# A change to a kernel

A Trainium2 kernel in raw Bass. Each change is traced through the code before it is run; then its result is given, and at the end why.

## The inputs

From the reference program:

~~~python
kernel_name = 'mk_gnn_resnorm_d2_gnn_r8_e5a633'
~~~

The reference program's inputs, by name, type and shape:

~~~text
x: float32 [6250, 256]
src: int32 [100000]
dst: int32 [100000]
L0_gnn_weight: float32 [512, 256]
L0_gnn_bias: float32 [256]
L1_gnn_W_gc: float32 [256, 256]
L1_gnn_b_gc: float32 [256]
L1_gnn_W_res: float32 [256, 256]
L1_gnn_b_res: float32 [256]
L1_gnn_Wg: float32 [256, 64]
L1_gnn_bg: float32 [64]
L1_gnn_w1: float32 [64, 256, 512]
L1_gnn_b1: float32 [64, 512]
L1_gnn_w2: float32 [64, 512, 256]
L1_gnn_b2: float32 [64, 256]
L1_gnn_gamma: float32 [256]
L1_gnn_beta: float32 [256]
~~~

## The kernel

This version passes the check below. Parts that the changes do not touch are left out, as marked.

~~~python
from contextlib import ExitStack
import concourse.bass as bass
from concourse import mybir
F32 = mybir.dt.float32
BF16 = mybir.dt.bfloat16
I32 = mybir.dt.int32
I16 = mybir.dt.int16
U8 = mybir.dt.uint8
F16 = mybir.dt.float16
U32 = mybir.dt.uint32
ALU = mybir.AluOpType
ACT = mybir.ActivationFunctionType
AX = mybir.AxisListType.X
P = 128
QUAD = 4
ROW = QUAD * P
WIN = 128
SUB = 32
GROUP = 8
WINS = GROUP // QUAD
# ... lines 21 to 23 left out
TABS = 3
PANEL_TILES = ((8, 9), (4, 21), (2, 74))
GROUP_PANELS = ((1, 1, 6),) * 9 + ((0, 2, 6), (0, 4, 4)) * 2
WINDOW = 4
# ... lines 28 to 33 left out
BANK_ROWS = 2
NORM_BANKS = 2
RING = 8
# ... lines 37 to 78 left out
def gnn_kernel(nc, x, src, dst, w0, bias0, w_gc, b_gc, w_res, b_res, w_gate, b_gate,
# ... lines 80 to 83 left out
    DC = D // P
    HC = H // P
    NT = -(-N // P)
    LAST = N - (NT - 1) * P
    NWIN = -(-EDGES // (2 * GROUP * P)) * 2 * WINS
    ET = QUAD * NWIN
    IT = ET // (2 * GROUP)
    assert IT == NT and NT % 2 == 1 and NT % SEVEN == 0 and D == 2 * P and NE <= P
    TD, groups = dense_plan()
    ST = (ET - TD) // GROUP
    ND = len(groups)
    assert ST * GROUP + TD == ET and WINDOW * (ND + 1) < ST and NT <= ST and ST % 2 == 0
    QROW0 = TD // QUAD
    CODES = SPAN * NT
    HALVES = ((0, SPLIT), (SPLIT, NT))
    BY_DVE = 4
    SLICES = DC * NT
    units_at = [[] for _ in range(ST)]
    slices_at = [(0, 0, 0)] * ST
    for w, units in enumerate(groups):
        for u, unit in enumerate(units):
            units_at[WINDOW * w + u * WINDOW // len(units)].append((w,) + unit)
        for k in range(WINDOW):
            slices_at[WINDOW * (w + 1) + k] = (w, SLICES * k // WINDOW, SLICES * (k + 1) // WINDOW)
    first_unit, first_panel, first_code = [], [], []
    u = p = 0
    for units in units_at:
        first_unit.append(u)
        first_panel.append(p)
        u += len(units)
        p += sum(last for unit in units for _, _, _, _, last in unit[2])
    NU, NPAN = u, p
    panels_by = [PANELS * (w + 1) for w in range(ND)]
    assert NU * QUAD == TD and NPAN == PANELS * ND
    def panel_adds(st):
        w, k = st // WINDOW - 2, st % WINDOW
        return [(w, ADDS * k + j) for j in range(ADDS)] if 0 <= w < ND and ADDS * k < PANELS else []
    acc_sparse, acc_dense, acc_final = [], [], []
    a = 0
    for L in range(2):
        a += 1
        acc_sparse.append([])
        acc_dense.append([])
        for st in range(ST + 2):
            if st > 1:
                a += WINS
                acc_sparse[L].append(a)
            a += len(panel_adds(st))
            if len(acc_dense[L]) == st // WINDOW - 2 and st % WINDOW == PANELS // ADDS - 1:
                acc_dense[L].append(a)
# ... lines 134 to 139 stand in the diff
    CH = -(-NWIN // P)
    LASTROWS = NWIN - (CH - 1) * P
    ACCW = NT * P + WIN - 16
    assert ACCW >= N + WIN and ACCW >= NT * P
    ASSIGN = 2 * N
    YROWS = 2 * NT * P
    TURNS = -(-NT // 4)
    SLOTS = NE * CAP
    MAXBLK = NE + ASSIGN // P
    BL = -(-(MAXBLK + 8) // 8) * 8
    h_d = nc.dram_tensor("h_scratch", (NT * P, D), F32).ap()
    x2_d = nc.dram_tensor("x2_scratch", (NT * P, D), F32).ap()
    y_d = nc.dram_tensor("y_scratch", (YROWS, D), F32).ap()
    y01_d = nc.dram_tensor("y01_scratch", (NT * P, D), F32).ap()
    slot_d = nc.dram_tensor("slot_scratch", (SLOTS + P, 1), I32).ap()
    with ExitStack() as ctx:
        def sb(name, shape, dt):
            return ctx.enter_context(nc.sbuf_tensor(name, shape, dt))
        def sem(name):
            return ctx.enter_context(nc.semaphore(name))
        acc = sb("acc", [P, DC, ACCW], F32)
        X = sb("X", [P, NT, D], F32)
        Y = sb("Y", [P, NT, D], F32)
        idx_t = sb("idx_t", [P, ET], I32)
        rel_t = sb("rel_t", [P, ET - TD], BF16)
        code_t = sb("code_t", [P, TD], F32)
        codes3 = sb("codes", [P, 3, CODES], BF16)
        iota_code = sb("iota_code", [P, CODES], F16)
        far_t = sb("far_t", [P, ET], I16)
        lohi_t = sb("lohi_t", [P, 4, ET], U8)
        win_row = sb("win_row", [1, NWIN - QROW0 + NPAN], I32)
        gath = sb("gath", [P, 2, GROUP, D], F32)
        sums_work = sb("sums_work", [P, 2 * GROUP * WIN], F32)
        oh_lo = sb("oh_lo", [P, TABS, 2, 4, P], BF16)
        oh_hi = sb("oh_hi", [P, TABS, 2, 4, NT], BF16)
        xT = sb("xT", [P, DC, P], F32)
        w0_s = sb("w0_s", [P, 2 * DC, D], F32)
# ... lines 177 to 190 stand in the diff
        shift_at = sb("shift_at", [P, NWIN - QROW0], F32)
        part_col = sb("part_col", [P, 1], F32)
        ones_f = sb("ones_f", [P, P], F32)
# ... lines 194 to 202 stand in the diff
        codes = [codes3[:, k, :] for k in range(3)] + [
            w0_s[:, DC:2 * DC, :].rearrange("p c n -> p (c n)")[:, 0:CODES // 2].bitcast(BF16)]
        RC = len(codes)
        cols = CH * ROW
        srcI, dstI = (yflat[:, k * cols:(k + 1) * cols].bitcast(I32) for k in range(2))
        srcF, dstF = (yflat[:, k * cols:(k + 1) * cols] for k in range(2, 4))
        srcT, dstT, relT, maskT, hiT, tmpT, srcN, dstN = (
            yflat[:, 4 * cols + k * ET:4 * cols + (k + 1) * ET] for k in range(8))
        rows = yflat[0:1, 4 * cols + 8 * ET:]
        at_row = [0]
        def row_of(n):
            at_row[0] += n
            return rows[:, at_row[0] - n:at_row[0]]
        tile_min, row_min = row_of(ET), row_of(NWIN)
        pair_min, two_min = row_of(PANEL_TILES[0][1]), row_of(PANEL_TILES[2][1])
        base_row = row_of(ET)
        off_row = tile_min[:, TD:ET]
        assert 4 * cols + 8 * ET + at_row[0] <= NT * D
        wmin = small[:, 0:QUAD * CH]
        onehot = sums_work[:, 0:2 * GROUP * SUB].rearrange("p (b k w) -> p b k w", b=2, k=GROUP)
        at_work = 2 * GROUP * SUB
        part_s = sums_work[:, at_work:at_work + 2 * WINS * D].rearrange("p (b q d) -> p b q d", b=2, q=WINS)
        at_work += 2 * WINS * D
        shift_s = sums_work[:, at_work:at_work + 2 * WINS * WIN].rearrange("p (b q w) -> p b q w", b=2, q=WINS)
        assert at_work + 2 * WINS * WIN <= 2 * GROUP * WIN
        gflat = gath[:, :, :, :].rearrange("p a k d -> p (a k d)")
        aflat = acc[:, :, :].rearrange("p c n -> p (c n)")
        at = [0]
        def carve(flat, n, pattern=None, dt=F32, **dims):
            a = flat[:, at[0]:at[0] + n]
            at[0] += n
            if dt is not F32:
                a = a.bitcast(dt)
            return a.rearrange(pattern, **dims) if pattern else a
        sums_s = carve(gflat, 2 * D, "p (b c n) -> p b c n", b=2, c=DC)
        blk_e, blk_s, blk_new = (gflat[0:1, 2 * D + k * BL:2 * D + (k + 1) * BL].bitcast(I32) for k in range(3))
        assert 3 * BL <= 2 * D + 2 * D
        x2_s = carve(gflat, 2 * D, "p (b d) -> p b d", b=2)
        junk = carve(gflat, 2 * D, "p (b d) -> p b d", b=2)
        stats = carve(gflat, 6 * NT, "p (t s) -> p t s", s=6)
        row_t = carve(gflat, 8 * NT, "p (k t) -> p k t", k=8)
        SS, RN, SUM, DIFF, VAR, RSTD, NMR, T0 = range(8)
        assert at[0] <= 2 * GROUP * D
# ... lines 246 to 251 left out
        assert at[0] <= 2 * GROUP * D - PAIR
        slot_flat = [sums_work[:, GROUP * WIN * h:GROUP * WIN * (h + 1)] for h in range(2)] + [
            w0_s[:, :, :].rearrange("p c n -> p (c n)"), gflat[:, 2 * GROUP * D - PAIR:2 * GROUP * D]]
# ... lines 255 to 262 left out
        both = carve(gflat, G * NE // 2, "p (t e) -> p t e", t=G, dt=BF16)
        before = carve(gflat, NE // 2, dt=BF16)
# ... lines 265 to 270 left out
        pick = oh_lo[:, :, :, :, :].rearrange("p a s t n -> p (a s t n)").bitcast(F32)[:, 0:2 * G * NE] \
# ... lines 272 to 283 left out
        assert at[0] <= 2 * GROUP * D
# ... lines 285 to 304 left out
        at[0] = GROUP * D
# ... lines 306 to 342 left out
        hist_done = sem("hist_done")
        acc_step = sem("acc_step")
        gath_full = [sem(f"gath_full{k}") for k in range(2 * GROUP)]
# ... lines 346 to 442 left out
        def bcast(vec, n=P):
            return vec.rearrange("(a n) -> a n", a=1).to_broadcast([n, vec.shape[0]])
        def load_w2(eng, e, b, cond=None):
            eng.dma_start(w2_s[:, b, :, :], w2[ds(e, 1), :, :].rearrange(
                "a (c p) d -> p (a c) d", p=P), cond=cond).then_inc(w2_full[b], 16)
            eng.dma_start(b2_s[:, b, :], b2[ds(e, 1), :].to_broadcast([P, D]), cond=cond
# ... lines 449 to 575 left out
        def _(pool):
# ... lines 577 to 582 left out
            pool.iota(iota_lo[:, :], pattern=[[1, P]], base=0, channel_multiplier=0,
                      allow_small_or_imprecise_dtypes=True).then_inc(const_set, 1)
            pool.iota(iota_code[:, :], pattern=[[1, CODES]], base=0, channel_multiplier=0,
# ... lines 586 to 595 left out
            def layer(L, table):
                for t in range(ET - TD):
                    half, k = t // GROUP % 2, t % GROUP
                    if k % 2 == 0:
                        wait_count(pool, pairs_done, ((ET - TD) * L + t) // 2 - GROUP + 1)
# ... lines 601 to 603 left out
                    ).then_inc(gath_full[half * GROUP + k], 16)
            def far_gathers(L, table):
                pool.wait_ge(acc_step, acc_final[L])
# ... lines 607 to 618 left out
            def stage(_, tiles):
                for i in tiles:
                    pool.tensor_tensor(X[:, ds(i, 1), :], X[:, ds(i, 1), :], bias_s[:, :].unsqueeze(1), ALU.add
# ... lines 622 to 685 left out
        def _(act):
# ... lines 687 to 711 left out
            def keep_part(L, st):
                g = ST * L + st
                act.wait_ge(pairs_done, GROUP // 2 * (g + 1))
# ... lines 715 to 717 left out
            def clear_sums(cols):
                n = cols.stop - cols.start if isinstance(cols, slice) else 2 * P
                return act.activation(acc[:, :, cols], small[:, 12:13].unsqueeze(2).to_broadcast([P, DC, n]), ACT.Copy)
            act.wait_ge(fill_set, 2)
            clear_sums(slice(0, ACCW)).then_inc(acc_step, 1)
            for st in range(ST):
                if st < NT:
                    act.dma_start(y_d[2 * P * st:2 * P * (st + 1), :].rearrange("(p r) d -> p r d", p=P),
                                  zero_s[:, :].unsqueeze(1).to_broadcast([P, 2, D])).then_inc(y_cleared, 16)
# ... lines 727 to 735 left out
            act.activation(rdeg[:, RS_IN, :], rdeg[:, R_IN, :], ACT.Sqrt)
            act.activation(rdeg[:, RS_OUT, :], rdeg[:, TMP, :], ACT.Sqrt).then_inc(sqrt_done, 1)
# ... lines 738 to 742 left out
            def square(_, tiles):
# ... lines 744 to 752 left out
                else:
                    clear_sums(slice(P * tiles[0], ACCW)).then_inc(acc_step, 1)
# ... lines 755 to 772 left out
            for st in range(ST):
# ... lines 774 to 804 left out
            for i in range(NT):
                last = act.activation(X[:, i, :], X[:, i, :], ACT.Copy, scale=rdeg[:, SQ_OUT, i:i + 1])
# ... lines 807 to 846 left out
            def norm_rows(g):
                act.wait_ge(norm_known, g + 1)
                for i, n in norm_groups[g]:
                    bank = banks[i // BANK_ROWS % RING]
                    for k in range(n):
                        last = act.activation(X[:, i + k, :], bank[:, k * D:(k + 1) * D], ACT.Identity,
# ... lines 853 to 866 left out
        def _(pe):
# ... lines 868 to 875 left out
                                        ident[0:m, 0:m])
                last.then_inc(tabs_turned, 1)
            pe.wait_ge(tabs_made, 3)
            for c in range(CH):
                for h in range(QUAD):
                    last = pe.transpose(banks[c][0:1, h * P:(h + 1) * P], wmin[:, QUAD * c + h:QUAD * c + h + 1],
                                        ident[:, :])
            last.then_inc(wmin_turned, 1)
            pe.wait_ge(base_made, 1)
            pe.matmul(banks[2][:, 0:512], ones_f[0:1, :], base_row[:, 0:512], start=True, stop=True)
            pe.matmul(banks[3][:, 0:ET - 512], ones_f[0:1, :], base_row[:, 512:ET], start=True, stop=True
                      ).then_inc(base_spread, 1)
            pe.matmul(banks[0][:, 0:ET - TD], ones_f[0:1, :], off_row, start=True, stop=True
                      ).then_inc(base_spread, 1)
            pe.wait_ge(tabs_made, 4)
            pe.matmul(banks[1][0:1, 0:1], small[:, 9:10], ones_f[:, 0:1], start=True, stop=True
                      ).then_inc(flag_summed, 1)
            pe.wait_ge(win_set, 1)
            pe.wait_ge(tabs_done, 2 * CH)
            pe.wait_ge(weights_in, 3 * 16)
            def sums(L, st):
                g = ST * L + st
                half = st % 2
                pe.wait_ge(onehot_ready, g + 1)
                wait_count(pe, part_ready, g)
                for k in range(GROUP):
                    q, t = k // QUAD, k % QUAD
                    pe.wait_ge(gath_full[half * GROUP + k], 16 * (g // 2 + 1))
                    last = pe.matmul(PARTB[SUB * t:SUB * (t + 1), q * D:(q + 1) * D], onehot[:, half, k, :],
                                     gath[:, half, k, :], start=True, stop=True)
                    if k % 2 == 1:
                        last.then_inc(pairs_done, 1)
            def shift(L, st):
                g = ST * L + st
                pe.wait_ge(shift_ready, g + 1)
                pe.wait_ge(part_ready, g + 1)
                if st > 0:
                    pe.wait_ge(acc_step, acc_sparse[L][st - 1])
                for q in range(WINS):
                    for c in range(DC):
                        last = pe.matmul(SHIFTB[:, (q * DC + c) * WIN:(q * DC + c + 1) * WIN],
# ... lines 917 to 928 stand in the diff
                w, lo, hi = slices_at[st]
                for j in range(max(a, lo), min(b, hi)):
                    c, h = j // NT, j % NT
                    if j == 0:
                        pe.wait_ge(evac_done, 2 * (NPAN * L + panels_by[w]))
                        if w > 1:
                            pe.wait_ge(acc_step, acc_dense[L][w - 2])
                        if L == 0 and w == 0:
                            for k in range(SEVEN):
                                pe.wait_ge(x_in[k], 16 if k < SEVEN - 1 else 32)
                    last = pe.matmul(DB[w % 2][:, c * P:(c + 1) * P], X[:, h, c * P:(c + 1) * P], panel[:, w % 2, h, :],
                                     start=(h == 0), stop=(h == NT - 1))
                    if j == SLICES - 1:
                        last.then_inc(dense_done, 1)
            def build(L, n, p, e, part):
                _, offset, tiles, first, last_part = part
                for k in range(tiles):
                    t = offset + k
                    pe.wait_ge(code_ready, n + t + 1)
                    halves_free = [max(2 * p + h + 1 - len(BB[L]), 2 * NPAN * L) for h in range(2)]
                    if k == 0 and first:
                        wait_count(pe, evac_done, halves_free[0])
                    start, stop = first and k == 0, last_part and k == tiles - 1
                    code = codes[(n + t) % RC]
                    (a0, a1), (b0, b1) = HALVES
                    pe.matmul(half_bank(L, p, 0)[:, 0:SPAN * (a1 - a0)], oh_lo[:, e % TABS, 0, t, :], code[:, SPAN * a0:SPAN * a1],
                              start=start, stop=stop)
                    if k == 0 and first:
                        wait_count(pe, evac_done, halves_free[1])
                    pe.matmul(half_bank(L, p, 1)[:, 0:SPAN * (b1 - b0)], oh_lo[:, e % TABS, 0, t, :], code[:, SPAN * b0:SPAN * b1],
                              start=start, stop=stop).then_inc(code_done, 1)
            def turn_x(L, i):
                if L == 0 and i % SEVEN == 0:
                    pe.wait_ge(x_in[i // SEVEN], 32 if i == NT - SEVEN else 16)
                wait_count(pe, prep_done, NT * L + i)
                for c in range(DC):
                    last = pe.transpose(TB[:, c * P:(c + 1) * P], X[:, i, c * P:(c + 1) * P], ident[:, :])
                last.then_inc(x_turned, 1)
            def prep(L, i):
                pe.wait_ge(xT_ready, NT * L + i + 1)
                for c in range(DC):
                    last = pe.matmul(MB[:, 0:D], xT[:, c, :], w0_s[:, c, :], start=(c == 0), stop=(c == DC - 1))
                last.then_inc(prep_mm, 1)
            def step(L, st):
# ... lines 973 to 979 stand in the diff
                lo, hi = slices_at[st][1:]
                chunks = 1 + sum(len(unit[2]) for unit in units_at[st])
                k = 1
                dense(L, st, lo, lo + (hi - lo) // chunks)
                if st > 0:
                    shift(L, st - 1)
                for _, _, unit_parts in units_at[st]:
                    pe.wait_ge(hist_ready, e + 1)
                    for part in unit_parts:
                        build(L, n, p, e, part)
                        p += part[4]
# ... lines 991 to 1004 stand in the diff
            for st in range(ST):
                step(0, st)
            shift(0, ST - 1)
            def far_sums(L):
                pe.wait_ge(acc_step, acc_final[L])
                beyond = pe.value_load(flag_s[0:1, 0:1], min_val=0, max_val=ET * P)
                with pe.If(beyond > 0):
                    with pe.Fori(0, ET) as t:
                        spaced_wait(pe, far_gath[L], 16 * (t + 1))
                        with pe.Fori(0, NFAR) as w:
                            pe.wait_ge(far_ready[L], NFAR * t + w + 1)
                            for c in range(DC):
                                last = pe.matmul(FARB[c][:, 0:FARW], far_rows[:, c * P:(c + 1) * P], far_onehot,
                                                 start=True, stop=True)
                            last.then_inc(far_mm[L], 1)
            def product(L, w, c0):
                def body(pair, tiles):
                    for b, i in enumerate(tiles):
                        pe.wait_ge(sums_staged[b], L * ((NT + 1 - b) // 2) + pair + 1)
                        wait_count(pe, x2_ready if L else sums_used, i - 1)
                        for c in range(DC):
                            last = pe.matmul(banks[b][:, 0:D], sums_s[:, b, c, :], w[:, c0 + c, :],
                                             start=(c == 0), stop=(c == DC - 1))
                        last.then_inc(sums_mm, 1)
                return body
            far_sums(0)
            pe.wait_ge(sums_final, 1)
            pe.wait_ge(weights0b_in, 16)
            in_pairs(pe, NT, product(0, w0_s, DC))
            pe.wait_ge(acc_step, acc_final[0] + 1)
            pe.wait_ge(sums_used, NT)
            pe.wait_ge(weights1_in, 16)
            pe.wait_ge(h_by_dve, BY_DVE * NG7)
            pe.wait_ge(h_by_act, (SEVEN - BY_DVE) * NG7)
            for st in range(ST):
                step(1, st)
            shift(1, ST - 1)
            far_sums(1)
            pe.wait_ge(sums_final, 2)
            pe.wait_ge(route_const, 10)
# ... lines 1045 to 1062 left out
            def ranks(g, half):
# ... lines 1064 to 1066 left out
                pe.matmul(o, ones_b, before.unsqueeze(1).to_broadcast([P, G, NE]), start=True, stop=False)
                for t in range(G - 1):
                    pe.matmul(o[:, t + 1:G, :], ones_b, both[:, t:t + 1, :].to_broadcast([P, G - 1 - t, NE]),
# ... lines 1070 to 1170 left out
        def _(dve):
            steps = [0]
            def link(ins):
                steps[0] += 1
                ins.then_inc(dve_step, 1)
                dve.wait_ge(dve_step, steps[0])
# ... lines 1177 to 1204 left out
            for mins, m in ((pair_min, 8), (b_min, 4), (c_min, 2)):
                n = mins.shape[1]
                last = v.tensor_copy(base_row[:, at_tile:at_tile + m * n].rearrange("p (q h) -> p q h", h=m),
                                     mins.unsqueeze(2).to_broadcast([1, n, m]))
                at_tile += m * n
            link(v.tensor_copy(base_row[:, TD:ET], tile_min[:, TD:ET]))
            last = v.tensor_tensor(off_row.rearrange("p (q h) -> p q h", h=QUAD),
                                   off_row.rearrange("p (q h) -> p q h", h=QUAD),
                                   q_min.unsqueeze(2).to_broadcast([1, NWIN - QROW0, QUAD]), ALU.subtract)
            link(last)
            dve.sem_inc(base_made, 1)
            at_win = 0
            for mins in (q_min, pair_min, b_min, c_min):
                n = mins.shape[1]
                last = v.tensor_copy(win_row[:, at_win:at_win + n], mins)
                at_win += n
            dve.wait_ge(tabs_done, 2 * CH)
            v.tensor_copy(srcN.bitcast(I32), srcT)
            link(v.tensor_copy(dstN.bitcast(I32), dstT))
            dve.wait_ge(base_spread, 2)
            for j in range(QUAD):
                at = slice(SUB * j, SUB * (j + 1))
                v.tensor_scalar(shift_at[at, :], banks[0][at, 0:ET - TD].rearrange("p (q h) -> p h q", h=QUAD)[:, j, :],
                                part_col[at, 0:1], float(-SUB * j), ALU.add, ALU.add)
            v.tensor_tensor(relT[:, 0:512], dstT[:, 0:512], banks[2][:, 0:512], ALU.subtract)
            link(v.tensor_tensor(relT[:, 512:ET], dstT[:, 512:ET], banks[3][:, 0:ET - 512], ALU.subtract))
            v.tensor_scalar(hiT.bitcast(I32), srcN.bitcast(I32), 7, None, ALU.arith_shift_right)
            v.tensor_copy(rel_t[:, :], relT[:, TD:ET])
            v.tensor_scalar(maskT[:, 0:TD], relT[:, 0:TD], float(SPAN), None, ALU.is_ge)
            link(v.tensor_tensor(tmpT[:, TD:ET], relT[:, TD:ET], banks[0][:, 0:ET - TD], ALU.add))
            link(v.tensor_scalar(tmpT[:, TD:ET], tmpT[:, TD:ET], float(WIN), None, ALU.is_ge))
            link(v.scalar_tensor_tensor(maskT[:, TD:ET], relT[:, TD:ET], float(SUB), tmpT[:, TD:ET],
                                        ALU.is_ge, ALU.max))
            link(v.tensor_copy(tmpT[:, 0:TD], hiT[:, 0:TD].bitcast(I32)))
            link(v.scalar_tensor_tensor(code_t[:, :], tmpT[:, 0:TD], float(SPAN), relT[:, 0:TD], ALU.mult, ALU.add))
            link(v.scalar_tensor_tensor(code_t[:, :], maskT[:, 0:TD], float(PAD), code_t[:, :], ALU.mult, ALU.add))
            v.scalar_tensor_tensor(relT, dstT, 1.0, maskT, ALU.add, ALU.mult)
            link(v.scalar_tensor_tensor(tmpT, dstT, float(N), maskT, ALU.is_lt, ALU.mult))
            v.tensor_scalar(far_t[:, :], relT, -1.0, None, ALU.add)
            link(v.tensor_reduce(small[:, 9:10], tmpT, AX, ALU.add))
            dve.sem_inc(tabs_made, 1)
            v.tensor_copy(lohi_t[:, 1, :], hiT.bitcast(I32))
            link(v.tensor_scalar(srcN.bitcast(I32), srcN.bitcast(I32), P - 1, None, ALU.bitwise_and))
            v.tensor_copy(lohi_t[:, 0, :], srcN.bitcast(I32))
            link(v.tensor_scalar(hiT.bitcast(I32), dstN.bitcast(I32), 7, None, ALU.arith_shift_right))
            v.tensor_copy(lohi_t[:, 3, :], hiT.bitcast(I32))
# ... lines 1251 to 1256 stand in the diff
            dve.wait_ge(const_set, 6)
            def one_hots(L, st):
# ... lines 1259 to 1266 stand in the diff
                g = ST * L + st
                wait_count(dve, shift_done, g - 1)
                for q in range(WINS):
                    last = v.tensor_scalar(shift_s[:, st % 2, q, :], iota_code[:, 0:WIN],
                                           shift_at[:, WINS * st + q:WINS * st + q + 1], None, ALU.is_equal)
                last.then_inc(shift_ready, 1)
# ... lines 1273 to 1279 stand in the diff
                            ALU.is_equal)
                last.then_inc(hist_ready, 1)
            def src_one_hots(u, t):
                e = HU + u
                if u < TABS:
                    dve.wait_ge(hist_done, HU)
                else:
                    dve.wait_ge(code_done, TD + QUAD * (u - TABS + 1))
                v.tensor_tensor(oh_lo[:, e % TABS, 0, :, :], iota_lo[:, :].unsqueeze(1).to_broadcast([P, QUAD, P]),
                                lohi_t[:, 0, t:t + QUAD].unsqueeze(2).to_broadcast([P, QUAD, P]), ALU.is_equal
                                ).then_inc(hist_ready, 1)
            def code_one_hots(L, u, t):
                for k in range(QUAD):
                    n = TD * L + QUAD * u + k
                    wait_count(dve, code_done, n + 1 - RC)
                    v.tensor_scalar(codes[n % RC], iota_code[:, :], code_t[:, t + k:t + k + 1], None, ALU.is_equal
                                    ).then_inc(code_ready, 1)
            added = [0]
            def add_windows(L, st):
                dve.wait_ge(shift_done, ST * L + st + 1)
                first = [dve.value_load(win_row[0:1, WINS * st + q:WINS * st + q + 1], min_val=0, max_val=N - 1)
                         for q in range(WINS)]
                for q in range(WINS):
                    dve.wait_ge(acc_step, added[0])
                    a = acc[:, :, bass.ds(first[q], WIN)]
                    v.tensor_tensor(a, a, SHIFTB[:, q * DC * WIN:(q + 1) * DC * WIN].rearrange(
                        "p (c w) -> p c w", c=DC), ALU.add).then_inc(acc_step, 1)
                    added[0] += 1
            def panel_row(t):
                at_row = NWIN - QROW0
                for m, n in PANEL_TILES:
                    if t < m * n:
                        return at_row + t // m
                    t -= m * n
                    at_row += n
            def first_tile(w, slot):
                return [t + part[1] for t, unit_parts in groups[w] for part in unit_parts
                        if part[0] == slot and part[3]][0]
            def add_panels(L, st):
                rows = [panel_row(first_tile(w, slot)) for w, slot in panel_adds(st)]
                first = [dve.value_load(win_row[0:1, r:r + 1], min_val=0, max_val=N - 1) for r in rows]
                for (w, slot), at_dst in zip(panel_adds(st), first):
                    dve.wait_ge(dense_done, ND * L + w + 1)
                    dve.wait_ge(acc_step, added[0])
                    a = acc[:, :, bass.ds(at_dst, SPAN)]
                    v.tensor_tensor(a, a, DB[w % 2][:, 0:DC * P].rearrange("p (c n) -> p c n", c=DC)
                                    [:, :, SPAN * slot:SPAN * (slot + 1)], ALU.add).then_inc(acc_step, 1)
                    added[0] += 1
            def step0(st):
                e = hist_first[st]
                u = first_unit[st]
                if st > 1:
                    add_windows(0, st - 2)
                degree_one_hots(e, TD + GROUP * st)
                for _, t, _ in units_at[st][0:1]:
                    code_one_hots(0, u, t)
                one_hots(0, st)
                for _, t, _ in units_at[st][0:1]:
                    degree_one_hots(e + 1, t)
                shifts(0, st)
                add_panels(0, st)
                for _, t, _ in units_at[st][1:]:
                    code_one_hots(0, u + 1, t)
                    degree_one_hots(e + 2, t)
                degree_one_hots(e + 1 + len(units_at[st]), TD + GROUP * st + QUAD)
            added[0] += 1
            for st in range(ST):
                step0(st)
            add_windows(0, ST - 2)
            add_windows(0, ST - 1)
            def far_windows(L):
                dve.wait_ge(acc_step, acc_final[L])
                beyond = dve.value_load(flag_s[0:1, 0:1], min_val=0, max_val=ET * P)
                with dve.If(beyond > 0):
                    dve.wait_ge(far_const, L + 1)
                    with dve.Fori(0, ET) as t:
                        v.tensor_copy(far_idx, idx_t[:, bass.ds(t, 1)])
                        v.tensor_copy(far_dst, far_t[:, bass.ds(t, 1)]).then_inc(far_step[L], 1)
                        spaced_wait(dve, far_step[L], (NFAR + 1) * t + 1)
                        dve.sem_inc(far_taken[L], 1)
                        with dve.Fori(0, NFAR) as w:
                            v.tensor_scalar(far_onehot, iota_far, far_dst, None, ALU.is_equal
                                            ).then_inc(far_ready[L], 1)
                            dve.wait_ge(far_mm[L], NFAR * t + w + 1)
                            v.tensor_scalar(far_dst, far_dst, float(-FARW), None, ALU.add)
                            for c in range(DC):
                                a = acc[:, c, bass.ds(FARW * w, FARW)]
                                last = v.tensor_tensor(a, a, FARB[c][:, 0:FARW], ALU.add)
                            last.then_inc(far_step[L], 1)
                            spaced_wait(dve, far_step[L], (NFAR + 1) * t + w + 2)
# ... lines 1370 to 1377 stand in the diff
            dve.wait_ge(y_back, 16 * SEVEN)
            def combine(_, tiles):
                for b, i in enumerate(tiles):
                    dve.wait_ge(sums_mm, i + 1)
                    yi = Y[:, ds(i, 1), :].rearrange("p a d -> p (a d)")
                    v.scalar_tensor_tensor(yi, banks[b][:, 0:D], rdeg[:, R_IN, ds(i, 1)], yi, ALU.mult, ALU.add
                                           ).then_inc(sums_used, 1)
            def residual(tiles):
                for b, i in enumerate(tiles):
                    spaced_wait(dve, x_biased, i + 1)
                    xi = X[:, ds(i, 1), :].rearrange("p a d -> p (a d)")
                    v.scalar_tensor_tensor(xi, Y[:, ds(i, 1), :].rearrange("p a d -> p (a d)"),
                                           row_t[:, RN, ds(i, 1)], xi, ALU.mult, ALU.add).then_inc(raw_ready, 1)
                for b, i in enumerate(tiles):
                    spaced_wait(dve, raw_ready, i + 1)
                    v.bn_stats(stats[:, ds(i, 1), :].rearrange("p a s -> p (a s)"),
                               X[:, ds(i, 1), :].rearrange("p a d -> p (a d)")).then_inc(stats_done, 1)
            def norms(s, n):
                spaced_wait(dve, norms_done, s + 1)
                rn = row_t[:, RN, ds(2 * G * s, n)]
                v.reciprocal(rn, rn).then_inc(norms_ready, 1)
                spaced_wait(dve, norms_ready, s + 1)
            def combine_and_finish(s, groups):
                n = G * len(groups)
                for q in range(0, n, 2):
                    combine(q, [2 * G * s + t for t in (q, q + 1) if t < n])
                    if not (isinstance(s, int) and s == 0):
                        if q == 0:
                            norms(s - 1, 2 * G)
                        residual([2 * G * (s - 1) + q, 2 * G * (s - 1) + q + 1])
            in_pairs(dve, NG7, combine_and_finish)
            left = NG7 // 2
            for i in range(2 * G * (left - 1) + G + 1, 2 * G * left, 2):
                residual([i, i + 1])
            norms(left, G)
            residual(list(range(2 * G * left, NT)))
            dve.wait_ge(stats_done, NT)
            def row_norm(roots):
                me, ve, mo, vo = (stats[:, :, k] for k in (1, 2, 4, 5))
                v.tensor_tensor(row_t[:, SUM, :], me, mo, ALU.add)
                v.tensor_tensor(row_t[:, VAR, :], ve, vo, ALU.add)
                link(v.tensor_tensor(row_t[:, DIFF, :], me, mo, ALU.subtract))
                link(v.tensor_tensor(row_t[:, DIFF, :], row_t[:, DIFF, :], row_t[:, DIFF, :], ALU.mult))
                link(v.scalar_tensor_tensor(row_t[:, VAR, :], row_t[:, DIFF, :], D / 4.0, row_t[:, VAR, :],
                                            ALU.mult, ALU.add))
                link(v.tensor_scalar(row_t[:, VAR, :], row_t[:, VAR, :], 1.0 / D, LN_EPS, ALU.mult, ALU.add))
# ... lines 1424 to 1426 left out
                link(v.scalar_tensor_tensor(row_t[:, NMR, :], row_t[:, SUM, :], -0.5, row_t[:, RSTD, :],
                                            ALU.mult, ALU.mult))
            row_norm(2)
            v.tensor_tensor(row_t[:, RSTD, :], row_t[:, RSTD, :], rdeg[:, RS_OUT, :], ALU.mult)
            v.tensor_tensor(row_t[:, NMR, :], row_t[:, NMR, :], rdeg[:, RS_OUT, :], ALU.mult)
            link(v.reciprocal(rdeg[:, SQ_OUT, :], rdeg[:, RS_OUT, :]))
            dve.sem_inc(scales_made, 1)
            def norm_x(_, tiles):
                for i in tiles[:BY_DVE]:
                    xi = X[:, ds(i, 1), :].rearrange("p a d -> p (a d)")
                    v.tensor_scalar(xi, xi, row_t[:, RSTD, ds(i, 1)], row_t[:, NMR, ds(i, 1)], ALU.mult, ALU.add
# ... lines 1438 to 1440 left out
            link(v.tensor_tensor(bias_s[:, :], bias_s[:, :], bias2_s[:, :], ALU.add))
            def add_bias(i):
                dve.wait_ge(prep_mm, NT + i + 1)
                dve.wait_ge(ys_stored, 16 * (NT + i))
                v.scalar_tensor_tensor(ys[:, :], MB[:, 0:D], rdeg[:, SQ_OUT, i:i + 1], bias_s[:, :], ALU.mult, ALU.add
# ... lines 1446 to 1465 left out
            for st in range(ST):
                step1(st)
            add_windows(1, ST - 2)
            add_windows(1, ST - 1)
# ... lines 1470 to 1473 left out
            def make_x2(tiles):
                for b, i in enumerate(tiles):
# ... lines 1476 to 1478 left out
                    v.scalar_tensor_tensor(x2_s[:, b, :], banks[b][:, 0:D], rdeg[:, RS_IN, ds(i, 1)],
                                           Y[:, ds(i, 1), :].rearrange("p a d -> p (a d)"), ALU.mult, ALU.add
# ... lines 1481 to 1484 left out
            def choose(g, half):
                dve.wait_ge(logit_mm, G * (g + 1))
                step(g, 1, v.tensor_tensor(
                    logit, banks[4 + half][:, 0:G * NE].rearrange("p (t e) -> p t e", t=G),
                    bg_s[:, :].unsqueeze(1).to_broadcast([P, G, NE]), ALU.add), spaced=True)
# ... lines 1490 to 1495 left out
            def mark(g):
                step(g, 4, v.tensor_copy(top2f.rearrange("p (t k) -> p t k", k=2), top8i[:, :, 0:2]))
                step(g, 5, v.tensor_tensor(pick.rearrange("p t k e -> p (t k) e"),
                                           iota_e.unsqueeze(1).to_broadcast([P, 2 * G, NE]),
                                           top2f.unsqueeze(2).to_broadcast([P, 2 * G, NE]), ALU.is_equal))
                v.tensor_copy(vals_t[:, ds(G * g, G), :], top8[:, :, 0:2])
                if isinstance(g, int) and g == NG7 - 1:
                    v.tensor_tensor(both[:, 0:G - 1, :], pick[:, 0:G - 1, 0, :], pick[:, 0:G - 1, 1, :], ALU.add)
                    step(g, 6, v.memset(both[:, G - 1, :], 0.0))
                    step(g, 7, v.tensor_tensor(both[0:LAST, G - 1, :], pick[0:LAST, G - 1, 0, :],
                                               pick[0:LAST, G - 1, 1, :], ALU.add))
                else:
                    dve.sem_inc(route_step, 1)
                    step(g, 7, v.tensor_tensor(both, pick[:, :, 0, :], pick[:, :, 1, :], ALU.add))
                dve.sem_inc(both_ready, 1)
            def place(s, g, half):
                dve.wait_ge(rank_mm, g + 1)
                o = banks[6 + half][:, 0:G * NE].rearrange("p (t e) -> p t e", t=G)
                for k in range(2):
                    last = v.tensor_tensor(prod[:, :, k, :], pick[:, :, k, :], o, ALU.mult)
                step(g, 8, last)
                step(g, 9, v.tensor_reduce(rank, prod.rearrange("p t k e -> p (t k) e"), AX, ALU.add))
                v.tensor_reduce(both_sum, both.rearrange("p t e -> p e t"), AX, ALU.add)
                v.scalar_tensor_tensor(slotf, top2f, float(CAP), rank, ALU.mult, ALU.add)
                step(g, 10, v.tensor_scalar(overf, rank, float(CAP), float(OVER), ALU.is_ge, ALU.mult))
                step(g, 11, v.tensor_tensor(before, before, both_sum, ALU.add))
                spaced_wait(dve, slots_stored[half], 32 * G * s)
                v.tensor_copy(ids_s[:, half, :, :], ids_t[:, ds(G * g, G), :]).then_inc(route_step, 1)
                step(g, 13, v.tensor_tensor(slot_s[:, half, :, :].rearrange("p t k -> p (t k)"), slotf, overf,
                                            ALU.add))
# ... lines 1526 to 1552 left out
            link(v.tensor_scalar(cnt[0:NE, 0:1], banks[4][0:NE, 0:1], float(CAP), float(P - 1), ALU.min, ALU.add))
# ... lines 1554 to 1566 left out
            link(v.tensor_scalar(blk_row[0:1, 0, :], ex, float(CAP), None, ALU.mult))
            link(v.tensor_tensor(blk_row[0:1, 1, :], iota_b[0:1, :], pre, ALU.subtract))
            link(v.scalar_tensor_tensor(blk_row[0:1, 2, :], blk_row[0:1, 1, :], float(P), blk_row[0:1, 0, :],
                                        ALU.mult, ALU.add))
# ... lines 1571 to 1576 left out
            link(v.tensor_tensor(blk_new[:, 2:BL], blk_row[0:1, 1, 2:BL], blk_row[0:1, 0, 2:BL], ALU.mult))
            link(v.tensor_scalar(cnt[0:1, 4:5], banks[2][0:1, 0:1], 3.0, 1.0, ALU.max, ALU.add))
# ... lines 1579 to 1582 left out
            link(v.tensor_scalar(vals_t[:, :, 0:1], vals_t[:, :, 1:2], 1.0, None, ALU.add))
            link(v.reciprocal(vals_t[:, :, 0:1], vals_t[:, :, 0:1]))
            link(v.tensor_tensor(vals_t[:, :, 1:2], vals_t[:, :, 1:2], vals_t[:, :, 0:1], ALU.mult))
            pairs = dve.value_load(blk_n[0:1, 0:1], min_val=2, max_val=(BL - 8) // 2)
            def row_ids(blk, n_before, b):
                dve.wait_ge(bid_full[b], 16 * (n_before + 1))
                spaced_wait(dve, xg_turned, blk - 1)
                v.tensor_scalar(tmp_s[:, 0:1], bids_all[:, ds(blk, 1)], float(N), float(-N), ALU.is_ge, ALU.mult
                                ).then_inc(gid_step, 1)
                spaced_wait(dve, gid_step, 3 * blk + 1)
                v.tensor_tensor(tmp_s[:, 1:2], bids_all[:, ds(blk, 1)], tmp_s[:, 0:1], ALU.add).then_inc(gid_step, 1)
# ... lines 1594 to 1604 left out
            def blocks(j):
                for b in range(2):
# ... lines 1607 to 1613 left out
                    v.tensor_tensor(yo_s[:, b, :], banks[6 + b][:, 0:D], b2_s[:, b, :], ALU.add
# ... lines 1615 to 1624 left out
            def add_experts(u):
                i, n = pair_units[u]
                dve.wait_ge(y_full[u % PAIR_SLOTS], 32 * (u // PAIR_SLOTS + 1))
                for k, before_it, done in ((0, None, ya_added), (1, ya_added, yb_added)):
                    for t in range(n):
# ... lines 1630 to 1632 left out
                        v.scalar_tensor_tensor(yi, y01_s[u % PAIR_SLOTS][:, k, t, :], vals_t[:, i + t, k:k + 1],
                                               yi, ALU.mult, ALU.add).then_inc(done, 1)
# ... lines 1635 to 1651 left out
            link(v.tensor_scalar(root_c, col_stat[:, :, 1], BN_EPS, None, ALU.add))
# ... lines 1653 to 1656 left out
            link(v.tensor_tensor(scale_c, root_c, gamma_c, ALU.mult))
            link(v.tensor_tensor(shift_c, col_stat[:, :, 0], scale_c, ALU.mult))
# ... lines 1659 to 1671 left out
            def row_scales(g):
# ... lines 1673 to 1676 left out
                link(v.scalar_tensor_tensor(row_t[:, NMR, i:i + n], row_stat[:, i:i + n, 0], -1.0, rstd,
                                            ALU.mult, ALU.mult))
# ... lines 1679 to 1706 left out
~~~

## The check

Each version is built for the chip and then run in the instruction-level simulator with its race detector on. The run must end, and the outputs must be finite and agree with the reference within bounds. A version can fail by a data race, a semaphore race, a deadlock, NaN or inf, wrong values, a read of memory that it has not written, or a refusal by the build. The simulator fills memory that was never written with NaN and refuses most reads of bytes that still belong to an earlier tile.

## Change 1, to the kernel above

~~~diff
--- before.py
+++ after.py
@@ -134,6 +134,9 @@
         acc_final.append(a)
     hist_first = [sum(WINS + len(units_at[k]) for k in range(st)) for st in range(ST)]
     HU = WINS * ST + NU
+    last_even = max(st for st in range(ST) if st // WINDOW % 2)
+    hist_last = [hist_first[last_even + 1] - 1 if last_even + 1 < ST else HU - 1,
+                 HU - 1 if (ST - 1) // WINDOW % 2 == 0 else hist_first[(ST - 1) // WINDOW * WINDOW] - 1]
     FULL = EDGES // ROW
     REST = EDGES - FULL * ROW
     NG7 = NT // SEVEN
@@ -177,14 +180,13 @@
         wg_s = sb("wg_s", [P, DC, NE], F32)
         ident = sb("ident", [P, P], F32)
         iota_lo = sb("iota_lo", [P, P], BF16)
-        iota_hi = iota_code[:, 0:NT]
         bias_s = sb("bias_s", [P, D], F32)
         bias2_s = sb("bias2_s", [P, D], F32)
         ys = bias2_s
         zero_s = bias_s
         bg_s = sb("bg_s", [P, NE], F32)
         rdeg = sb("rdeg", [P, 6, NT], F32)
-        DEG_IN, DEG_OUT, R_IN, RS_IN, RS_OUT, TMP = range(6)
+        DEG_OUT, DEG_IN, R_IN, RS_IN, RS_OUT, TMP = range(6)
         SQ_OUT = TMP
         flag_s = sb("flag_s", [1, 1], I32)
         small = sb("small", [P, 16], F32)
@@ -194,9 +196,11 @@
         blk_n = sb("blk_n", [1, 1], I32)
         banks = [ctx.enter_context(nc.psum_tensor(f"bank{i}", [P, 512], F32)) for i in range(8)]
         PARTB, SHIFTB = banks[0], banks[1]
-        HISTB = [banks[2][:, NT * k:NT * (k + 1)] for k in range(2)]
+        row_lo = banks[2][:, 0:P]
+        row_hi, row_sub = row_lo[:, 0:NT], row_lo[:, 0:SUB]
         TB, MB = banks[3][:, 0:D], banks[3][:, D:2 * D]
         DB = banks[4:6]
+        HISTB = [bank[:, DC * P:DC * P + 2 * NT].rearrange("p (s n) -> p s n", s=2) for bank in DB]
         BB = [[banks[k] for k in ks] for ks in ((6, 7), (6, 7, 2))]
         yflat = Y[:, :, :].rearrange("p t d -> p (t d)")
         panel = yflat.rearrange("p (b h n) -> p b h n", b=2, h=NT)
@@ -917,12 +921,15 @@
                                          part_s[:, st % 2, q, c * P:(c + 1) * P], shift_s[:, st % 2, q, :],
                                          start=True, stop=True)
                 last.then_inc(shift_done, 1)
-            def degrees(e):
-                b = e % TABS
+            def degrees(e, st):
+                b, k = e % TABS, (st // WINDOW + 1) % 2
+                if st % WINDOW == 0 and st >= 3 * WINDOW and e == hist_first[st]:
+                    pe.wait_ge(acc_step, acc_dense[0][st // WINDOW - 3])
                 for t in range(QUAD):
                     for s in range(2):
-                        last = pe.matmul(HISTB[s], oh_lo[:, b, s, t, :], oh_hi[:, b, s, t, :],
-                                         start=(e + s + t == 0), stop=(e == HU - 1 and t == QUAD - 1),
+                        last = pe.matmul(HISTB[k][:, s, :], oh_lo[:, b, s, t, :], oh_hi[:, b, s, t, :],
+                                         start=(t == 0 and e in (hist_first[0], hist_first[WINDOW])),
+                                         stop=(t == QUAD - 1 and e in (hist_last[0], hist_last[1])),
                                          skip_group_check=True)
                 last.then_inc(hist_done, 1)
             def dense(L, st, a, b):
@@ -973,7 +980,7 @@
                 e = hist_first[st] if L == 0 else HU + first_unit[st]
                 if L == 0:
                     pe.wait_ge(hist_ready, e + 1)
-                    degrees(e)
+                    degrees(e, st)
                     e += 1
                 n = TD * L + QUAD * first_unit[st]
                 p = NPAN * L + first_panel[st]
@@ -991,14 +998,14 @@
                         dense(L, st, lo + (hi - lo) * k // chunks, lo + (hi - lo) * (k + 1) // chunks)
                         k += 1
                     if L == 0:
-                        degrees(e)
+                        degrees(e, st)
                     n += QUAD
                     e += 1
                 if st < NT:
                     turn_x(L, st)
                 if L == 0:
                     pe.wait_ge(hist_ready, e + 1)
-                    degrees(e)
+                    degrees(e, st)
                 sums(L, st)
                 if st < NT:
                     prep(L, st)
@@ -1251,6 +1258,7 @@
             link(v.tensor_scalar(dstN.bitcast(I32), dstN.bitcast(I32), P - 1, None, ALU.bitwise_and))
             link(v.tensor_copy(lohi_t[:, 2, :], dstN.bitcast(I32)))
             dve.wait_ge(flag_summed, 1)
+            v.tensor_copy(row_lo, iota_lo[:, :])
             link(v.tensor_copy(flag_s[:, :], banks[1][0:1, 0:1]))
             dve.sem_inc(win_set, 1)
             dve.wait_ge(weights_in, 3 * 16)
@@ -1259,8 +1267,9 @@
                 g = ST * L + st
                 if g >= 2:
                     dve.wait_ge(pairs_done, GROUP // 2 * (g - 1))
+                ascending = iota_code[:, 0:SUB] if L else row_sub
                 v.tensor_tensor(onehot[:, st % 2, :, :],
-                                iota_code[:, 0:SUB].unsqueeze(1).to_broadcast([P, GROUP, SUB]),
+                                ascending.unsqueeze(1).to_broadcast([P, GROUP, SUB]),
                                 rel_t[:, GROUP * st:GROUP * (st + 1)].unsqueeze(2)
                                 .to_broadcast([P, GROUP, SUB]), ALU.is_equal).then_inc(onehot_ready, 1)
             def shifts(L, st):
@@ -1273,7 +1282,7 @@
             def degree_one_hots(e, t):
                 wait_count(dve, hist_done, e - TABS + 1)
                 for s in range(2):
-                    for o, io, w, part in ((oh_lo, iota_lo[:, :], P, 0), (oh_hi, iota_hi, NT, 1)):
+                    for o, io, w, part in ((oh_lo, row_lo, P, 0), (oh_hi, row_hi, NT, 1)):
                         last = v.tensor_tensor(
                             o[:, e % TABS, s, :, :], io.unsqueeze(1).to_broadcast([P, QUAD, w]),
                             lohi_t[:, 2 * s + part, t:t + QUAD].unsqueeze(2).to_broadcast([P, QUAD, w]),
@@ -1370,8 +1379,10 @@
                 dve.sem_inc(sums_final, 1)
             far_windows(0)
             dve.wait_ge(hist_done, HU)
-            v.tensor_scalar(rdeg[:, DEG_IN, :], HISTB[1], 1.0, None, ALU.max)
-            link(v.tensor_scalar(rdeg[:, DEG_OUT, :], HISTB[0], 1.0, None, ALU.max))
+            deg_both = rdeg[:, DEG_OUT:DEG_IN + 1, :]
+            link(v.tensor_scalar(deg_both, HISTB[0], 1.0, None, ALU.mult))
+            link(v.tensor_tensor(deg_both, deg_both, HISTB[1], ALU.add))
+            link(v.tensor_scalar(deg_both, deg_both, 1.0, None, ALU.max))
             v.reciprocal(rdeg[:, R_IN, :], rdeg[:, DEG_IN, :])
             link(v.reciprocal(rdeg[:, TMP, :], rdeg[:, DEG_OUT, :]))
             dve.sem_inc(deg_ready, 1)
~~~

### Trace

1. Hunks in order.
 - New host values `last_even` and `hist_last` name the last histogram step per bank.
 - `iota_hi` is dropped, and rdeg rows 0 and 1 become DEG_OUT, DEG_IN.
 - `row_lo`, `row_hi`, `row_sub` are views of bank 2, columns 0:128. HISTB becomes two views, one in each of banks 4 and 5 (`DB`), columns 256 to 256+2*NT, shaped [P, 2, NT].
 - `degrees(e, st)` picks bank `k = (st // WINDOW + 1) % 2`, adds a wait on `acc_step`, and has new start and stop flags. Three calls pass `st`.
 - DVE copies `iota_lo` into `row_lo`. The layer 0 one-hots and the degree one-hots read `row_sub`, `row_lo`, `row_hi`.
 - The degree finish is a copy of HISTB[0], an add of HISTB[1], and a max with 1.

2. Sizes. PANEL_TILES gives TD = 72 + 84 + 148 = 304, and ND is 9 + 4 = 13. ET = 16*NT, and the matmul `banks[3][:, 0:ET - 512]` needs ET at most 1024. NT is odd and, if SEVEN is 7 as its name says, a multiple of 7. `WINDOW * (ND + 1) < ST` asks 56 < (16*NT - 304)/8, so NT > 47, and NT = 49 fits with ST = 60. HISTB ends at column 256 + 98 = 354, inside the 512 columns of a bank. Even NT = 63 ends at 382. Space closes.

3. Operands. `v.tensor_copy(row_lo, iota_lo[:, :])` writes fp32 words into PSUM, so the 4-byte write rule holds. Each changed `tensor_tensor` has one PSUM input and one SBUF input (`rel_t` or `lohi_t`). The add `deg_both, deg_both, HISTB[1]` also has only one PSUM input. All are legal for the Vector engine.

4. Is `row_lo` overwritten while in use? Bank 2 held the base spread, which DVE read into relT before this copy, in order and through links. `BB[0]` is banks 6 and 7, so layer 0 builds leave bank 2 alone. `BB[1]` includes bank 2, but PE enters `step(1, st)` only behind `h_by_dve`, which follows the last layer 0 one-hot on DVE. Does the copy precede `dve.wait_ge(const_set, 6)`? It does. Whether an earlier wait covers iota_lo lies in the lines left out before `base_row` is built, so that ordering stays undecided here.

5. Which dense group shares the histogram's bank? `slices_at[WINDOW * (w + 1) + k]` puts group w into steps with st // 4 = w + 1. Its bank is DB[w % 2], and degrees use (st // 4 + 1) % 2 = (w + 2) % 2 = w % 2. They are the same bank. Window 0 (st 0..3) uses k = 1 with no dense work. Window 1 uses k = 0 beside dense group 0. Window 2 uses k = 1 beside dense group 1.

6. Does the accumulator add read the bank being written? `panel_adds` in window 3 handles w = 1 in bank 5, while PE in window 3 writes bank 4. The new wait at st = 12 is `acc_dense[0][0]`, after group 0's adds left bank 4. That covers the reuse side.

7. The other side: at the start of window w + 2, DVE reads bank w % 2 after `dense_done`. The last `degrees(e, st)` of step st-1 comes after that dense matmul on PE, in the same bank, with index E-1 where E = hist_first[st]. DVE's waits before `add_panels` are `hist_done` at E-2 for index E, then E-1 for index E+1. Completion of E-1 needs `hist_done` at E. `shift_done` and `pairs_done` there concern step st-2, and `code_done` concerns builds before that last degrees call. No printed wait orders the two. The columns are disjoint (0:256 against 256 up), but it is one bank on the same quadrants. In time, several long DVE one-hot operations stand between, so a real overlap looks unlikely. It is a possible bank conflict.

8. Start flags within a histogram step. The first call has e = hist_first[0] = 0, k = 1:
 - t=0, s=0: start true, writes columns 256..304.
 - t=0, s=1: start true, writes columns 305..353.
 - t=1, s=0: start false.
 The Trainium skill's PSUM page states that a first matmul clears the written bits of the whole 2 KiB bank over its quadrants, not only of its own columns. The second start therefore clears the bits of columns 256..304, and the t=1, s=0 matmul overwrites the t=0 out-degree counts. 128 edges vanish from DEG_OUT. At e = hist_first[4] the same happens in bank 4.

9. Could the checking model clear only the written columns? The version before gives evidence. There `start=(e + s + t == 0)` was true only for HISTB[0] in bank 2. HISTB[1], columns 49..97, never had a start, though `pe.matmul(banks[2][:, 0:512], ...)` had written the base row there and set the bits. With column-local clearing, DEG_IN would have gained base values, yet that version passes. Clearing is bank-wide.

10. Dense starts. `start=(h == 0)` fires at j = 0 (c = 0) and j = NT (c = 1) for each group, in the bank holding the open histogram. In window 1, the degrees at st = 4 set bits in bank 4, and then dense j = 0 clears them. The next `degrees` call has start false and finds clear bits, so it replaces the running counts with one quad's counts. The c = 1 start does so again mid-window. Thirteen groups give 26 such losses, split over banks 4 and 5. Only what follows the last clear in each bank survives. Does the histogram damage dense in return? Its own starts come at e = hist_first[0], before any dense work, and e = hist_first[4], issued before dense j = 0. Dense sums are intact.

11. Effect. `deg_both` is finite because every column was written, and max with 1 keeps the reciprocals finite. Degrees are far too small, so R_IN, RS_IN and RS_OUT are too large. Aggregates and norms move well beyond rounding. `skip_group_check=True` stands on the histogram matmuls; whether the builder objects to a dense start beside that open group is not shown.

12. Weighing. The lost counts of steps 8 and 10 happen on every schedule. The bank overlap of step 7 depends on timing or on how strict the detector is, and the iota_lo order is unseen. The forecast is finite but wrong values from truncated degree histograms.

Verdict before the run: it gives wrong values (chance of passing: 4 in 100).

### Result

The version failed with a data race.

~~~text
PsumBankConflict: PSUM bank conflict (core 0): DVE READ(bank4) and the earlier PE WRITE(bank4) both use PSUM bank 4, partitions 0-31, and nothing orders them: the earlier instruction is PE instruction #560 and engine DVE is only synchronized with PE instructions through #550.
Prior Instruction I-8203 :  PE Matmult out=[dt.float32@bank4_set+305:[[512, 128], [1, 49]]] in=[dt.bfloat16@oh_hi_set+343:[[1176, 128], [1, 49]], dt.bfloat16@oh_lo_set+896:[[3072, 128], [1, 128]]] start_tensor_calc=False stop_tensor_calc=False tile_size=(128, 128) tile_position=(0, 0)  update:S[hist_done]++1
Current Instruction I-19453 : DVE TensorTensor out=[dt.float32@acc_set:R[DVE_tmp_19456][[12768, 128], [6384, 2], [1, 16]]] in=[dt.float32@acc_set:R[DVE_tmp_19456][[12768, 128], [6384, 2], [1, 16]], dt.float32@bank4_set:[[512, 128], [128, 2], [1, 16]]] op=AluOpType.add  update:S[acc_step]++1
~~~

## Trying a fix

Step 7: PE #560, a histogram matmul at column 305 of bank 4, follows `dense_done`, while DVE's panel add is synchronized only through #550. A repair needs a `hist_done` wait there. Steps 8 and 10 also hold, so counts must leave PSUM per window, under one start.

~~~diff
--- before.py
+++ after.py
@@ -135,7 +135,4 @@
     hist_first = [sum(WINS + len(units_at[k]) for k in range(st)) for st in range(ST)]
     HU = WINS * ST + NU
-    last_even = max(st for st in range(ST) if st // WINDOW % 2)
-    hist_last = [hist_first[last_even + 1] - 1 if last_even + 1 < ST else HU - 1,
-                 HU - 1 if (ST - 1) // WINDOW % 2 == 0 else hist_first[(ST - 1) // WINDOW * WINDOW] - 1]
     FULL = EDGES // ROW
     REST = EDGES - FULL * ROW
@@ -923,12 +920,14 @@
                 last.then_inc(shift_done, 1)
             def degrees(e, st):
-                b, k = e % TABS, (st // WINDOW + 1) % 2
-                if st % WINDOW == 0 and st >= 3 * WINDOW and e == hist_first[st]:
-                    pe.wait_ge(acc_step, acc_dense[0][st // WINDOW - 3])
+                win = st // WINDOW
+                b, k = e % TABS, (win + 1) % 2
+                if e == hist_first[win * WINDOW] and win != 2:
+                    pe.wait_ge(acc_step, acc_dense[0][win - 3] if win > 2 else 1)
+                    pe.matmul(DB[k][:, 0:DC * P + 2 * NT], ones_f[:, :],
+                              small[:, 12:13].to_broadcast([P, DC * P + 2 * NT]), start=True, stop=(win > ND))
                 for t in range(QUAD):
                     for s in range(2):
                         last = pe.matmul(HISTB[k][:, s, :], oh_lo[:, b, s, t, :], oh_hi[:, b, s, t, :],
-                                         start=(t == 0 and e in (hist_first[0], hist_first[WINDOW])),
-                                         stop=(t == QUAD - 1 and e in (hist_last[0], hist_last[1])),
+                                         start=False, stop=False,
                                          skip_group_check=True)
                 last.then_inc(hist_done, 1)
@@ -945,5 +944,5 @@
                                 pe.wait_ge(x_in[k], 16 if k < SEVEN - 1 else 32)
                     last = pe.matmul(DB[w % 2][:, c * P:(c + 1) * P], X[:, h, c * P:(c + 1) * P], panel[:, w % 2, h, :],
-                                     start=(h == 0), stop=(h == NT - 1))
+                                     start=(L == 1 and h == 0), stop=(h == NT - 1 and (L == 1 or c == DC - 1)))
                     if j == SLICES - 1:
                         last.then_inc(dense_done, 1)
@@ -1325,5 +1324,13 @@
                 return [t + part[1] for t, unit_parts in groups[w] for part in unit_parts
                         if part[0] == slot and part[3]][0]
+            deg_both = rdeg[:, DEG_OUT:DEG_IN + 1, :]
             def add_panels(L, st):
+                if L == 0 and st % WINDOW == 0 and panel_adds(st):
+                    group = st // WINDOW - 2
+                    dve.wait_ge(hist_done, hist_first[st])
+                    if group == 0:
+                        v.tensor_scalar(deg_both, HISTB[0], 1.0, None, ALU.mult)
+                    else:
+                        v.tensor_tensor(deg_both, deg_both, HISTB[group % 2], ALU.add)
                 rows = [panel_row(first_tile(w, slot)) for w, slot in panel_adds(st)]
                 first = [dve.value_load(win_row[0:1, r:r + 1], min_val=0, max_val=N - 1) for r in rows]
@@ -1380,7 +1387,5 @@
             far_windows(0)
             dve.wait_ge(hist_done, HU)
-            deg_both = rdeg[:, DEG_OUT:DEG_IN + 1, :]
-            link(v.tensor_scalar(deg_both, HISTB[0], 1.0, None, ALU.mult))
-            link(v.tensor_tensor(deg_both, deg_both, HISTB[1], ALU.add))
+            link(v.tensor_tensor(deg_both, deg_both, HISTB[((ST - 1) // WINDOW + 1) % 2], ALU.add))
             link(v.tensor_scalar(deg_both, deg_both, 1.0, None, ALU.max))
             v.reciprocal(rdeg[:, R_IN, :], rdeg[:, DEG_IN, :])
~~~

The wait counts every histogram step before the read. One zero matmul opens each bank for panels and counts together, no later layer 0 start clears them, and DVE saves the counts before the bank reopens. Windows 0 and 2 share one opening; the last window is added at the end. Remaining risks are the group check on slices of one opened region, left-out uses of `rdeg`, and column 12 of `small`, which likely holds zero. Chance of passing: 66 in 100.

The patched version passed the check.

The pass confirms that the patched order and values satisfy the check; the patched version was not run on a chip. The new `hist_done` wait cures the race. The patch gives up the running PSUM totals, one per bank, for sums in `deg_both`. "so counts must leave PSUM per window" is false: zeroing the panel columns between groups and using no start there would also keep them. That column 12 of `small` is zero rested partly on left-out lines. No run tested the start changes alone.

## Why change 1 failed

The rule that decides is in the message and on the PSUM page of the Trainium skill: two engines must be ordered per bank and 32-partition quadrant, so disjoint columns do not help.

Before the change, the histogram lay in bank 2, and DVE read its counts there only after `dve.wait_ge(hist_done, HU)`. In banks 4 and 5 the last dense matmul was PE's last write before DVE's panel adds, so `dense_done` covered them.

On a chip a real overlap would raise `PSUM_COLLISION`. The printed code orders nothing, but DVE's operations in between may keep the two apart (not run).

The trace in hindsight. Step 12 went wrong. Step 7 had the exact pair and the missing count: "Completion of E-1 needs `hist_done` at E". It then leaned on "several long DVE one-hot operations stand between", and step 12 called the conflict one that "depends on timing or on how strict the detector is".

The detector judges by known order, not by overlap in time. By that rule step 7's own counts, E-2 and E-1 against E, fail every run. The fault also comes first: the read is at st = 8, while the lost degrees show only in values used after the last layer 0 step.

The value fault of steps 8 and 10 was not reached by the failing run, and no run showed it alone. It follows from the bank-wide clear. The patched version mended it together with the race, so its pass does not separate the two.

To carry over. When an accumulator moves into a PSUM bank that another engine also reads, compare every such read with the semaphore count of the last earlier write to any column of that bank in the same quadrants, and check that the next write there waits for the read. Where no chain of waits orders the two, this race detector fails the version whatever the timing, and it can do so before a wrong output is seen.
